# A change to a kernel

A Trainium2 kernel in raw Bass. Each change is traced through the code before it is run; then its result is given, and at the end why.

## The inputs

The reference program's inputs, by name, type and shape:

~~~text
x: float32 [8, 256, 256]
ctx_1024: float32 [8, 256, 256]
mask_BxSxS2_ik1: int32 [8, 256, 256]
L0_xattn_Wq: float32 [256, 256]
L0_xattn_bq: float32 [256]
L0_xattn_Wk: float32 [256, 256]
L0_xattn_bk: float32 [256]
L0_xattn_Wv: float32 [256, 256]
L0_xattn_bv: float32 [256]
L0_xattn_Wo: float32 [256, 256]
L0_xattn_bo: float32 [256]
L0_ffn_router_W: float32 [256, 8]
L0_ffn_router_b: float32 [8]
L0_ffn_W1: float32 [8, 256, 1024]
L0_ffn_b1: float32 [8, 1024]
L0_ffn_W2: float32 [8, 1024, 256]
L0_ffn_b2: float32 [8, 256]
L1_xattn_w_q: float32 [1024, 256]
L1_xattn_w_k: float32 [1024, 256]
L1_xattn_w_v: float32 [1024, 256]
L1_xattn_w_o: float32 [256, 1024]
L1_ffn_gate_w: float32 [8, 256]
L1_ffn_w1: float32 [8, 1024, 256]
L1_ffn_w2: float32 [8, 256, 1024]
L1_ffn_w3: float32 [8, 1024, 256]
L2_ffn_CB: float32 [256, 256]
L2_ffn_SCB: float32 [256]
L2_ffn_bias: float32 [256]
L3_xattn_Wq: float32 [256, 256]
L3_xattn_bq: float32 [256]
L3_xattn_Wk: float32 [256, 256]
L3_xattn_bk: float32 [256]
L3_xattn_Wv: float32 [256, 256]
L3_xattn_bv: float32 [256]
L3_ffn_w1: float32 [1024, 256]
L3_ffn_conv_w: float32 [1024, 1, 3]
L3_ffn_conv_b: float32 [1024]
L3_ffn_w2: float32 [256, 1024]
~~~

## The kernel

This version passes the check below. Parts that the changes do not touch are left out, as marked.

~~~python
from contextlib import ExitStack, contextmanager
import concourse.bass as bass
from concourse import mybir
F32 = mybir.dt.float32
F32R = mybir.dt.float32r
BF16 = mybir.dt.bfloat16
I32 = mybir.dt.int32
U32 = mybir.dt.uint32
ALU = mybir.AluOpType
ACT = mybir.ActivationFunctionType
AX = mybir.AxisListType
P = 128
B, S, D = 8, 256, 256
DK = D // P
TT = B * S // P
TB = S // P
# ... lines 17 to 21 left out
NEG = -float(2 ** 100)
# ... lines 23 to 40 left out
def layer_norm(nc, top, tag, x, xt, ident, first=None, router=None):
    SLOTS = 2
    with top.stage() as ctx:
        def sb(name, shape, dt=F32):
            return ctx.enter_context(nc.sbuf_tensor(tag + name, shape, dt))
# ... lines 46 to 55 left out
        if router:
            @block.sync
            def _(sp):
                rows = router[3].rearrange("(n p) d -> p n d", p=P)
                sp.dma_start(rows, router[4][:, :].unsqueeze(1).to_broadcast([P, rows.shape[1], D])
# ... lines 61 to 63 left out
        def _(dve):
            if first:
                dve.wait_ge(first, 16)
# ... lines 67 to 79 left out
            dve.tensor_scalar(mean[:, :], total[:, :], 0.5, None, ALU.mult).then_inc(comb, 1)
            dve.wait_ge(comb, 7)
            dve.wait_ge(rooted, 1)
            dve.reciprocal(guess[:, :], root[:, :]).then_inc(comb, 1)
            dve.wait_ge(comb, 8)
            dve.tensor_tensor(total[:, :], guess[:, :], guess[:, :], ALU.mult).then_inc(comb, 1)
            dve.wait_ge(comb, 9)
            dve.tensor_tensor(diff[:, :], total[:, :], vareps[:, :], ALU.mult).then_inc(comb, 1)
            dve.wait_ge(comb, 10)
            dve.tensor_scalar(total[:, :], diff[:, :], -0.5, 1.5, ALU.mult, ALU.add).then_inc(comb, 1)
            dve.wait_ge(comb, 11)
            dve.tensor_tensor(rstd[:, :], guess[:, :], total[:, :], ALU.mult).then_inc(comb, 1)
            dve.wait_ge(comb, 12)
            for b in range(B):
                if b >= SLOTS and not router:
                    dve.wait_ge(transposed, b - SLOTS + 1)
                for t in range(b * TB, (b + 1) * TB):
                    dve.tensor_scalar(xn[:, t if router else t % (SLOTS * TB), :], x[:, t, :], mean[:, t:t + 1],
                                      rstd[:, t:t + 1], ALU.subtract, ALU.mult).then_inc(normed, 1)
        @block.tensor
        def _(pe):
            def logits(b):
                pe.wait_ge(evacuated, b + 1)
                for t in range(b * TB, (b + 1) * TB):
                    for k in range(DK):
                        mm = pe.matmul(lg[:, t * E:(t + 1) * E], xt[:, k, t * P:(t + 1) * P], router[0][:, k, :],
                                       start=(k == 0), stop=(k == DK - 1))
                return mm
            for b in range(B):
                if b >= SLOTS:
                    pe.wait_ge(evacuated, b - SLOTS + 1)
                for t in range(TB):
                    pe.wait_ge(normed, b * TB + t + 1)
                    row = b * TB + t
                    for k in range(DK):
                        mm = pe.transpose(tp[:, b % SLOTS, k, t * P:(t + 1) * P],
                                          xn[:, row if router else row % (SLOTS * TB), k * P:(k + 1) * P], ident[:, :])
                mm.then_inc(transposed, 1)
                if router and b >= 1:
                    logits(b - 1)
            if router:
                logits(B - 1).then_inc(logits_done, 1)
        @block.scalar
        def _(act):
            act.wait_ge(comb, 6)
            act.activation(root[:, :], vareps[:, :], ACT.Sqrt).then_inc(rooted, 1)
            for b in range(B):
                act.wait_ge(transposed, b + 1)
                act.activation(xt[:, :, b * S:(b + 1) * S], tp[:, b % SLOTS, :, :], ACT.Copy).then_inc(evacuated, 1)
            if router:
                act.wait_ge(logits_done, 1)
                act.activation(router[1][:, :, :], lg[:, 0:TT * E].rearrange("p (t e) -> p t e", t=TT), ACT.Copy
                               ).then_inc(logits_out, 1)
def attention0(nc, top, x, xt, io, consts):
    G, NG, W = 4, H // 4, 32
    U = H // 2
    HB = P // D0
    HALF, ROWS = P // 2, 3 * D0
    AHEAD = U + 1
    PARTS = ((0, 0, 1), (0, 1, 0))
    LAND = 16 * len(PARTS[0]) * DK
    ST, SC, OB, MB = 0, 2, 4, 6
    with top.stage() as ctx:
        def sb(name, shape, dt=F32):
            return ctx.enter_context(nc.sbuf_tensor("a0_" + name, shape, dt))
        wq, wk, wv = (sb(n, [P, DK, D]) for n in ("wq", "wk", "wv"))
        wo = sb("wo", [P, NG, D])
        bqk = sb("bqk", [P, 2, DK])
        bv = sb("bv", [P, D])
        sel = sb("sel", [P, P])
        ctxT = sb("ctxT", [P, 2, DK, S])
        mask, maskT = sb("mask", [P, TB, S], I32), sb("maskT", [P, TB, S], I32)
        neg, negT = sb("neg", [P, 3, TB, S], BF16), sb("negT", [P, 3, TB, S], BF16)
        part = sb("part", [P, 2, 2, DK, S], F32R)
# ... lines 154 to 159 stand in the diff
        rrow = sb("rrow", [P, NG, S])
        oraw, onorm = sb("oraw", [P, NG, S]), sb("onorm", [P, NG, S])
        ps = ctx.enter_context(nc.psum_tensor("a0_ps", [P, 8, 512], F32))
        O = ps[:, OB:OB + 2, :].rearrange("p a (c n) -> p (a c) n", c=2)
        (qk_in, v_in, out_in, ctx_in0, ctx_in1, mask_in, set_done, ones_set, q_proj, k_proj, v_proj, q_high, k_high, q_low, k_low,
         q_stacked, v_out, neg_ready, s_ready, max_done, mt_ready, mhi_done, mlo_done, mrow_landed, st_ready,
         exp_done, pv_done, o_out, sums_landed, recip_landed, l_ready, recip_done, norm_done, wo_ready, resid_done) = (
             top.semaphore("a0_" + n) for n in (
                 "qk_in", "v_in", "out_in", "ctx_in0", "ctx_in1", "mask_in", "set_done", "ones_set", "q_proj", "k_proj", "v_proj",
                 "q_high", "k_high", "q_low", "k_low", "q_stacked", "v_out", "neg_ready", "s_ready", "max_done",
                 "mt_ready", "mhi_done", "mlo_done", "mrow_landed", "st_ready", "exp_done", "pv_done", "o_out",
                 "sums_landed", "recip_landed", "l_ready", "recip_done", "norm_done", "wo_ready", "resid_done"))
        k_stacked = top.for_indirect("a0_k_stacked")
        ctx_in = (ctx_in0, ctx_in1)
        block = ctx.enter_context(nc.Block())
        def is_batch(b):
            return 0 <= b < B
        def is_unit(m):
            return 0 <= m < B * U
        def bank(m):
            return ST if m < AHEAD and m % 2 else SC
        def to_stack(engine, w, n, b):
            for t, which in enumerate(PARTS[w]):
                if which == n:
                    for j in range(DK):
                        engine.dma_start((qs, ks)[w][j * HALF + t * D0:j * HALF + (t + 1) * D0, b % 3, :, :].bitcast(F32),
                                         part[:, n, w, j, :].bitcast(F32)).then_inc((q_stacked, k_stacked)[w], 16)
        steps = range(-2 * U, B * U + 6)
        @block.sync
        def _(sp):
            def load_ctx(b):
                if b >= 2:
                    sp.wait_ge(v_proj, b - 1)
                sp.dma_start(ctxT[:, b % 2, :, :], io["ctxT"][b].rearrange("(k p) s -> p k s", p=P)
                             ).then_inc(ctx_in[b % 2], 16)
            def load_mask(b):
                if b >= 1:
                    sp.wait_ge(neg_ready, b)
                sp.dma_start(mask[:, :, :], io["mask"][b].rearrange("(t p) s -> p t s", p=P)).then_inc(mask_in, 16)
                sp.dma_start(maskT[:, :, :], io["maskT"][b].rearrange("(t p) s -> p t s", p=P)).then_inc(mask_in, 16)
            def stack(b):
                if b >= 3:
                    sp.wait_ge(st_ready, (b - 2) * U)
                sp.wait_ge(q_high, b + 1)
                to_stack(sp, 0, 0, b)
                sp.wait_ge(q_low, b + 1)
                to_stack(sp, 0, 1, b)
            def shift_rows(b):
                sp.wait_ge(mlo_done, b + 1)
                for n in range(2):
                    for j in range(2):
                        row = j * HALF + ROWS + n
                        sp.dma_start(qs[row:row + 1, b % 3, :, :].bitcast(F32), mpart[j * U:(j + 1) * U, n, :].bitcast(F32)
                                     ).then_inc(mrow_landed, 16)
            sp.dma_start(bqk[:, :, :], io["a0_bqk"]).then_inc(qk_in, 16)
            for dst, name in ((wq, "a0_wq"), (wk, "a0_wk")):
                sp.dma_start(dst[:, :, :], io[name].rearrange("k p n -> p k n")).then_inc(qk_in, 16)
            load_ctx(0)
            load_mask(0)
            for i in range(-2, B):
                if is_batch(i + 2):
                    stack(i + 2)
                if i == -2:
                    sp.dma_start(wv[:, :, :], io["a0_wv"].rearrange("k p n -> p k n")).then_inc(v_in, 16)
                    sp.dma_start(bv[:, :], io["a0_bv"]).then_inc(v_in, 16)
                    load_ctx(1)
                    sp.dma_start(wo[:, :, :], io["a0_wo"].rearrange("k p n -> p k n")).then_inc(out_in, 16)
                    sp.dma_start(sel[:, :], io["a0_sel"]).then_inc(out_in, 16)
                if is_batch(i + 3):
                    load_mask(i + 3)
                if is_batch(i + 3) and i + 3 >= 2:
                    load_ctx(i + 3)
                if is_batch(i + 1):
                    shift_rows(i + 1)
        @block.tensor
        def _(pe):
            def project(w, which, src, done):
                for c in range(DK):
                    for k in range(DK):
                        mm = pe.matmul(ps[:, MB + which, c * S:(c + 1) * S], w[:, k, c * P:(c + 1) * P], src[k],
                                       start=(k == 0), stop=(k == DK - 1))
                mm.then_inc(done, 1)
            def queries(b):
                if b == 0:
                    pe.wait_ge(qk_in, 16 * 3)
                if b >= 4:
                    pe.wait_ge(resid_done, b - 3)
                project(wq, 0, [xt[:, k, b * S:(b + 1) * S] for k in range(DK)], q_proj)
            def keys(b):
                pe.wait_ge(ctx_in[b % 2], 16 * (b // 2 + 1))
                if b >= 1:
                    pe.wait_ge(v_out, b)
                project(wk, 1, [ctxT[:, b % 2, k, :] for k in range(DK)], k_proj)
            def values(b):
                pe.wait_ge(k_low, b + 1)
                if b == 0:
                    pe.wait_ge(v_in, 16 * 2)
                if b >= 3:
                    pe.wait_ge(norm_done, 2 * (b - 2))
                for t in range(TB):
                    for k in range(DK):
                        mm = pe.matmul(ps[:, MB + 1, t * S:(t + 1) * S], ctxT[:, b % 2, k, t * P:(t + 1) * P], wv[:, k, :],
                                       start=(k == 0), stop=(k == DK - 1))
                mm.then_inc(v_proj, 1)
            def shut(first, which, b):
                for j in range(2):
# ... lines 266 to 289 stand in the diff
                if is_unit(m):
# ... lines 291 to 301 stand in the diff
                    pe.wait_ge(o_out, 2 * (b - 1) + 1)
                for t in range(TB):
                    mm = pe.transpose(ps[0:H, OB, t * P:(t + 1) * P], top_s[:, t, :, :].rearrange("p j u -> p (j u)"),
                                      consts["ident"][:, :])
                mm.then_inc(mt_ready, 1)
            def weigh(b, n):
                pe.wait_ge(exp_done, b * U + (2 * n + 2))
                if n == 0:
                    pe.wait_ge(v_out, b + 1)
                    pe.wait_ge(mlo_done, b + 1)
                    if b == 0:
                        pe.wait_ge(ones_set, 2)
                if n == NG // 2 and b >= 1:
                    pe.wait_ge(o_out, 2 * b)
                for t in range(TB):
                    for g in range(G):
                        mm = pe.matmul(O[W * g:W * (g + 1), n, :], V[:, b % 3, t, G * n + g, :],
                                       pT[:, n % 2, g, t, :], start=(t == 0), stop=(t == TB - 1))
                mm.then_inc(pv_done, 1)
            def spread_sums(b):
                made = min(b + 4, B)
                if b == 0:
                    pe.wait_ge(out_in, 16 * 2)
                pe.wait_ge(recip_landed, (b + 1) * (16 * G))
                pe.wait_ge(q_low, made)
                pe.wait_ge(k_low, made)
                if b + 3 >= B:
                    pe.wait_ge(v_out, B)
                for c in range(2):
                    pe.matmul(ps[:, MB + c, :], sel[:, :], rrow[:, 2 * c:2 * c + 2, :].rearrange("p a n -> p (a n)"),
                              start=True, stop=True).then_inc(l_ready, 1)
            def output(b, t):
                if t == 0:
                    pe.wait_ge(norm_done, b * 2 + 2)
                for n in range(NG):
                    mm = pe.matmul(ps[:, MB, t * S:(t + 1) * S], onorm[:, n, t * P:(t + 1) * P], wo[:, n, :],
                                   start=(n == 0), stop=(n == NG - 1))
                if t == TB - 1:
                    mm.then_inc(wo_ready, 1)
            for k in steps:
                i, u = k // U, k % U
                scores(k)
                if u == 0 and is_batch(i + 2):
                    queries(i + 2)
                if u == 1 and is_batch(i + 2):
                    keys(i + 2)
                if u == 3 and is_batch(i - 1):
                    spread_sums(i - 1)
                if u in (2, 4, 6) and is_batch(i):
                    weigh(i, u // 2 - 1)
                if u in (4, 5) and is_batch(i - 1):
                    output(i - 1, u - 4)
                if u == 6 and is_batch(i + 1):
                    turn_maxima(i + 1)
                if u == 7 and is_batch(i + 2):
                    values(i + 2)
                if u == 7 and is_batch(i):
                    weigh(i, NG - 1)
        @block.gpsimd
        def _(pool):
            def stack(b):
                if b >= 3:
                    pool.wait_ge(st_ready, (b - 2) * U)
                pool.wait_ge(k_high, b + 1)
                to_stack(pool, 1, 0, b)
                pool.wait_ge(k_low, b + 1)
                to_stack(pool, 1, 1, b)
            pool.memset(ks[:, :, :, :].bitcast(F32), 1.0).then_inc(set_done, 1)
            pool.wait_ge(set_done, 1)
            for b in range(B):
                stack(b)
        @block.scalar
        def _(act):
            act.wait_ge(qk_in, 16 * 3)
            def high(b, n, proj, done):
                act.wait_ge(proj, b + 1)
                if b >= 1:
                    act.wait_ge((q_stacked, k_stacked)[n], b * LAND)
                for c in range(DK):
                    a = act.activation(part[:, 0, n, c, :], ps[:, MB + n, c * S:(c + 1) * S], ACT.Identity,
                                       bias=bqk[:, n, c:c + 1])
                a.then_inc(done, 1)
            def exps(k):
                b, u = k // U, k % U
                act.wait_ge(st_ready, k + 1)
                if k >= 4:
                    act.wait_ge(pv_done, k // 2 - 1)
                act.activation(pT[:, u // 2 % 2, 2 * (u % 2):2 * (u % 2) + 2, :, :].rearrange("p j t n -> p j (t n)"),
                               ps[:, ST:ST + 2, :], ACT.Exp, scale=float(D0) ** -0.5).then_inc(exp_done, 1)
            def split_maxima(b):
                act.wait_ge(mt_ready, b + 1)
                if b >= 1:
                    act.wait_ge(mrow_landed, b * 64)
                act.mul(mpart[:, 0, :], ps[0:H, OB, 0:S], -1.0).then_inc(mhi_done, 1)
            def turn_sums(b):
                act.wait_ge(o_out, b * 2 + 2)
                for g in range(G):
                    act.dma_start(sums[g * W:(g + 1) * W, :], oraw[g * W + D0:g * W + D0 + 1, :, :]
                                 ).then_inc(sums_landed, 16)
            def spread_rows(b):
                act.wait_ge(recip_done, b + 1)
                for g in range(G):
                    act.dma_start(rrow[g * W + D0:g * W + D0 + 1, :, :], recip[g * W:(g + 1) * W, :]
                                 ).then_inc(recip_landed, 16)
            for k in steps:
                i, u = k // U, k % U
                if is_unit(k):
                    exps(k)
                if u == 0 and is_batch(i - 1):
                    turn_sums(i - 1)
                if u == 2 and is_batch(i - 1):
                    spread_rows(i - 1)
                if u == 0 and is_batch(i + 2):
                    high(i + 2, 0, q_proj, q_high)
                if u == 1 and is_batch(i + 2):
                    high(i + 2, 1, k_proj, k_high)
                if u == 6 and is_batch(i + 1):
                    split_maxima(i + 1)
        @block.vector
        def _(dve):
            dve.memset(V[:, :, :, :, :], 0.0).then_inc(ones_set, 1)
            dve.memset(rrow[:, :, :], 0.0).then_inc(ones_set, 1)
            dve.wait_ge(ones_set, 2)
            dve.memset(V[:, :, :, :, D0:D0 + 1].rearrange("p s t h w -> p (s t) h w"), 1.0).then_inc(ones_set, 1)
            dve.wait_ge(qk_in, 16 * 3)
            def prepare(b):
                dve.wait_ge(mask_in, b * 32 + 32)
                if b >= 3:
                    dve.wait_ge(st_ready, (b - 2) * U)
                dve.tensor_scalar(neg[:, b % 3, :, :], mask[:, :, :], 0.0, NEG, ALU.is_equal, ALU.mult)
                dve.tensor_scalar(negT[:, b % 3, :, :], maskT[:, :, :], 0.0, NEG, ALU.is_equal, ALU.mult
                                  ).then_inc(neg_ready, 1)
            def low(b, n, ready, done):
                dve.wait_ge(ready, b + 1)
                for c in range(DK):
                    a = dve.scalar_tensor_tensor(out=part[:, 1, n, c, :], in0=ps[:, MB + n, c * S:(c + 1) * S],
                                                 scalar=bqk[:, n, c:c + 1], in1=part[:, 0, n, c, :],
                                                 op0=ALU.add, op1=ALU.subtract)
                a.then_inc(done, 1)
            def add_bias(b):
                dve.wait_ge(v_proj, b + 1)
                if b == 0:
                    dve.wait_ge(v_in, 16 * 2)
                if b >= 3:
                    dve.wait_ge(pv_done, (b - 2) * NG)
                dve.tensor_tensor(V[:, b % 3, :, :, 0:D0], ps[:, MB + 1, :].rearrange("p (t h w) -> p t h w", t=TB, h=H),
                                  bv[:, :].rearrange("p (h w) -> p h w", h=H).unsqueeze(1).to_broadcast([P, TB, H, D0]),
                                  ALU.add).then_inc(v_out, 1)
            def maximum(m):
# ... lines 451 to 459 stand in the diff
                                         op0=ALU.mult, op1=ALU.subtract).then_inc(mlo_done, 1)
            def take_out(b, c):
                dve.wait_ge(pv_done, b * NG + 2 * c + 2)
                if b >= 1:
                    dve.wait_ge(norm_done, b * 2)
                    dve.wait_ge(sums_landed, b * (16 * G))
                dve.tensor_copy(oraw[:, 2 * c:2 * c + 2, :].rearrange("p a n -> p (a n)"), ps[:, OB + c, :]
                                ).then_inc(o_out, 1)
            def reciprocals(b):
                dve.wait_ge(sums_landed, (b + 1) * (16 * G))
                if b >= 1:
                    dve.wait_ge(recip_landed, b * (16 * G))
                dve.reciprocal(recip[:, :], sums[:, :]).then_inc(recip_done, 1)
            def normalise(b):
                for c in range(2):
                    dve.wait_ge(l_ready, b * 2 + c + 1)
                    if b >= 1:
                        dve.wait_ge(wo_ready, b)
                    dve.tensor_tensor(onorm[:, 2 * c:2 * c + 2, :].rearrange("p a n -> p (a n)"),
                                      oraw[:, 2 * c:2 * c + 2, :].rearrange("p a n -> p (a n)"), ps[:, MB + c, :],
                                      ALU.mult).then_inc(norm_done, 1)
            def residual(b):
                dve.wait_ge(wo_ready, b + 1)
                xs = x[:, b * TB:(b + 1) * TB, :]
                dve.tensor_tensor(xs, ps[:, MB, :].rearrange("p (t d) -> p t d", t=TB), xs, ALU.add
                                  ).then_inc(resid_done, 1)
# ... lines 486 to 491 stand in the diff
                if u == 1 and is_batch(i + 2):
                    low(i + 2, 1, k_high, k_low)
                if u == 1 and is_batch(i - 1):
                    reciprocals(i - 1)
                if u == 2 and is_batch(i + 2):
                    prepare(i + 2)
                if u == 3 and is_batch(i - 1):
                    normalise(i - 1)
                if u == 4 and is_batch(i):
                    take_out(i, 0)
                if u == 5 and is_batch(i - 1):
                    residual(i - 1)
                if u == 6 and is_batch(i + 1):
                    split_maxima(i + 1)
                if u == 7 and is_batch(i + 2):
                    add_bias(i + 2)
                if u == 7 and is_batch(i):
                    take_out(i, 1)
def attention1(nc, top, x, xt, io, consts):
    U, W = H // 2, D1
    TRI = S + P
    SCORE, SHARE, TURN, VALUE, OUT = 2, 3, 4, 5, 10
    PASSES = ((0, 0), (1, 0), (0, 1))
    QK, OB, SB, TB_ = 0, 1, 2, 6
    with top.stage() as ctx:
        def sb(name, shape, dt=F32):
            return ctx.enter_context(nc.sbuf_tensor("a1_" + name, shape, dt))
        high = [sb("w%s_high" % n, [P, DK, H * W], F32R) for n in "qkv"] + [sb("wo_high", [P, U, D], F32R)]
        low = [sb("w%s_low" % n, [P, DK, H * W], F32R) for n in "qkv"] + [sb("wo_low", [P, U, D], F32R)]
        wq, wk, wv, wo = ((h[:, :, :], l[:, :, :]) for h, l in zip(high, low))
        ctx_raw = sb("ctx_raw", [P, 2, DK, S])
        src = sb("src", [P, 2, 2, 2, DK, S], F32R)
        qk = sb("qk", [P, 2, 2, 2, S], F32R)
        V = sb("V", [P, TB, H, W])
        work = sb("work", [P, 2 * 2 * 2 * TRI])
        top_s, bias, total, recip = (sb(n, [P, 2, TB, 2]) for n in ("top_s", "bias", "total", "recip"))
        prob, pT = (work[:, i * 4 * TRI:(i + 1) * 4 * TRI].rearrange("p (s i n) -> p s i n", s=2, i=2)
                    for i in range(2))
        in_V = V[:, :, :, :].rearrange("p t h w -> p (t h w)")
        raw = [r.rearrange("p (a n) -> p a n", a=w.shape[1])
               for r, w in zip((in_V, work[:, 0:DK * H * W]) * 2, high)]
        o = [sb("o_" + n, [P, 2 * U, S], F32R) for n in ("high", "low")]
        ps = ctx.enter_context(nc.psum_tensor("a1_ps", [P, 8, 512], F32))
        o_ps = ps[:, TB_:TB_ + 2, TRI:TRI + P]
        (wq_in, wk_in, wv_in, wo_in, wq_high, wk_high, wv_high, wo_high, wq_split, wk_split, wv_split, wo_split,
         ctx_in0, ctx_in1, src_high, src_split, qk_proj, v_proj, qk_high, qk_low,
         v_out, s_ready, max_done, bias_done, exp_done, recip_done, shares_done, t_ready, t_out0, t_out1, pv_done,
         o_high, o_low, wo_ready, resid_done) = (
             top.semaphore("a1_" + n) for n in (
                 "wq_in", "wk_in", "wv_in", "wo_in", "wq_high", "wk_high", "wv_high", "wo_high", "wq_split",
                 "wk_split", "wv_split", "wo_split", "ctx_in0", "ctx_in1", "src_high", "src_split",
                 "qk_proj", "v_proj", "qk_high", "qk_low", "v_out", "s_ready",
                 "max_done", "bias_done", "exp_done", "recip_done", "shares_done", "t_ready", "t_out0", "t_out1",
                 "pv_done", "o_high", "o_low", "wo_ready", "resid_done"))
        ctx_in = (ctx_in0, ctx_in1)
        block = ctx.enter_context(nc.Block())
        def every_step(engine, step):
            for n in range(OUT):
                step(0, n)
            with engine.Fori(0, B // 2 - 1) as pair:
                for n in range(OUT, OUT + 2 * U):
                    step(pair, n)
            for n in range(OUT + (B - 2) * U, OUT + B * U):
                step(0, n)
        def is_unit(n):
            return 0 <= n < B * U
        def upto(pair, n, each=1, of=1):
            return pair * (2 * U // of * each) + (n + 1) * each
        @block.sync
        def _(sp):
            def load(b, s):
                sp.dma_start(ctx_raw[:, s, :, :], io["ctxT"][bass.ds(b, 1)].rearrange("b (k p) s -> p (b k) s", p=P)
                             ).then_inc(ctx_in[s], 16)
# ... lines 565 to 576 left out
        def _(pe):
            pe.sem_inc(wo_ready, 12)
            def three(out, left, right, start=True, stop=True):
                todo = [(a, b, c) for a, b in PASSES for c in range(len(left[0]))]
                for i, (a, b, c) in enumerate(todo):
                    mm = pe.matmul(out, left[a][c], right[b][c], start=start and i == 0,
# ... lines 583 to 598 left out
            def output(pair, m):
# ... lines 600 to 605 left out
                for c in (c0, c0 + 1):
                    mm = three(ps[:, OB, t * S:(t + 1) * S],
# ... lines 608 to 610 left out
            def turn(pair, u):
# ... lines 612 to 618 left out
                for i in range(2):
                    for n in range(3):
                        mm = pe.transpose(ps[:, TB_ + i, n * P:(n + 1) * P], prob[:, s, i, n * P:(n + 1) * P],
                                          consts["ident"][:, :])
                mm.then_inc(t_ready, 1)
            def scores(pair, u):
# ... lines 625 to 629 left out
                for i in range(2):
                    for t in range(TB):
                        diagonal = t * (S + P)
                        pe.matmul(ps[:, SB + 2 * s + i, diagonal:diagonal + P], consts["identb"][:, :],
                                  consts["tri"][:, 0, :], start=(t == 0), stop=False, skip_group_check=True)
                pe.wait_ge(qk_low, upto(pair, u))
                for t in range(TB):
                    for n, (a, b) in enumerate(PASSES):
                        for i in range(2):
                            r = slice(i * W, (i + 1) * W)
                            mm = pe.matmul(ps[:, SB + 2 * s + i, t * S:(t + 1) * S],
                                           qk[r, s, a, 0, t * P:(t + 1) * P], qk[r, s, b, 1, :], start=False, stop=(n == len(PASSES) - 1),
                                           skip_group_check=True)
                mm.then_inc(s_ready, 1)
            def project(pair, u):
# ... lines 645 to 652 left out
                for which, w in enumerate((wq, wk)):
                    mm = three(ps[:, QK, which * S:(which + 1) * S],
# ... lines 655 to 657 left out
            def project_values(pair, u):
# ... lines 659 to 663 left out
                for t in range(TB):
                    three(ps[:, SB + t, :],
# ... lines 666 to 675 left out
        def _(act):
# ... lines 677 to 688 left out
            def turned(pair, u):
# ... lines 690 to 692 left out
                act.activation(pT[:, u % 2, 0, :], ps[:, TB_, 0:TRI], ACT.Copy).then_inc(t_out0, 1)
            def exps(pair, u):
                s = u % 2
                act.wait_ge(s_ready, upto(pair, u))
# ... lines 697 to 702 left out
                for i in range(2):
                    for t in range(TB):
                        act.activation(prob[:, s, i, t * P:(P if t == 0 else TRI)],
                                       ps[:, SB + 2 * s + i, t * S:(t * S + P * (t + 1))], ACT.Exp,
                                       bias=bias[:, s, t, i:i + 1], scale=float(D1) ** -0.5,
                                       accum_out=total[:, s, t, i:i + 1]).then_inc(exp_done, 1)
            def value_half(pair, u):
# ... lines 710 to 714 left out
                act.activation(V[:, 0, 8 * (u // 4 % 2):8 * (u // 4 % 2) + 8, :],
                               ps[:, SB, :].rearrange("p (h w) -> p h w", w=W), ACT.Copy).then_inc(v_out, 1)
            def parts(pair, u):
                s = u % 2
                act.wait_ge(qk_proj, upto(pair, u))
                if u >= 2:
                    act.wait_ge(s_ready, upto(pair, u - 2))
                act.activation(qk[:, s, 0, :, :].rearrange("p a n -> p (a n)"), ps[:, QK, :], ACT.Copy
# ... lines 723 to 736 left out
        def _(dve):
# ... lines 738 to 754 left out
            def residual(pair, u):
                dve.wait_ge(wo_ready, 12 + upto(pair, u))
                xs = x[:, bass.ds(pair * (2 * TB) + u // U * TB, TB), :]
                dve.tensor_tensor(xs, ps[:, OB, :].rearrange("p (t d) -> p t d", t=TB), xs, ALU.add
                                  ).then_inc(resid_done, 1)
            def turned(pair, u):
# ... lines 761 to 763 left out
                dve.tensor_copy(pT[:, u % 2, 1, :], ps[:, TB_ + 1, 0:TRI]).then_inc(t_out1, 1)
            def maxima(pair, u):
                s = u % 2
                dve.wait_ge(s_ready, upto(pair, u))
# ... lines 768 to 770 left out
                for t in range(TB):
                    dve.tensor_reduce(top_s[:, s, t, :], ps[:, SB + 2 * s:SB + 2 * s + 2, t * S:t * S + P * (t + 1)], AX.X, ALU.max
                                      ).then_inc(max_done, 1)
                dve.wait_ge(max_done, upto(pair, u, 2))
                dve.tensor_scalar(bias[:, s, :, :], top_s[:, s, :, :], -float(D1) ** -0.5, None, ALU.mult
                                  ).then_inc(bias_done, 1)
            def value_half(pair, u):
# ... lines 778 to 780 left out
                dve.tensor_copy(V[:, 1, 8 * (u // 4 % 2):8 * (u // 4 % 2) + 8, :],
                                ps[:, SB + 1, :].rearrange("p (h w) -> p h w", w=W)).then_inc(v_out, 1)
# ... lines 783 to 788 left out
            def parts(pair, u):
                s = u % 2
                dve.wait_ge(qk_high, upto(pair, u))
                dve.tensor_tensor(qk[:, s, 1, :, :].rearrange("p a n -> p (a n)"), ps[:, QK, :],
# ... lines 793 to 842 left out
def gates0(nc, top, logits, hot, weight, consts):
    with top.stage() as ctx:
        def sb(name, shape, dt=F32):
            return ctx.enter_context(nc.sbuf_tensor("g0_" + name, shape, dt))
# ... lines 847 to 860 left out
        def _(dve):
            step = chained(dve, chain)
            step(dve.tensor_tensor(lb[:, :, :], logits[:, :, :], over_t(bias), ALU.add))
            step(dve.tensor_reduce(m[:, :], lb[:, :, :], AX.X, ALU.max))
            dve.tensor_tensor(lb[:, :, :], lb[:, :, :], over_e(m), ALU.subtract).then_inc(shifted, 1)
            dve.wait_ge(exped, 1)
            step(dve.tensor_reduce(s[:, :], ex[:, :, :], AX.X, ALU.add))
            step(dve.reciprocal(r[:, :], s[:, :]))
            step(dve.tensor_tensor(pr[:, :, :], ex[:, :, :], over_e(r), ALU.mult))
            step(dve.tensor_reduce(weight[:, :], pr[:, :, :], AX.X, ALU.max))
            step(dve.tensor_tensor(eq[:, :, :], pr[:, :, :], over_e(weight), ALU.is_equal))
            step(dve.tensor_tensor(eq[:, :, :], eq[:, :, :], over_t(rank), ALU.mult))
            step(dve.tensor_reduce(s[:, :], eq[:, :, :], AX.X, ALU.max))
# ... lines 874 to 876 left out
def gates1(nc, top, logits, hot1, hot2, m1, m2, consts):
    with top.stage() as ctx:
# ... lines 879 to 883 left out
        def _(dve):
            step = chained(dve, chain)
            def first_hot(out, values, largest):
# ... lines 887 to 889 left out
                step(dve.tensor_reduce(s[:, :], out[:, :, :], AX.X, ALU.max))
                step(dve.tensor_tensor(out[:, :, :], out[:, :, :], over_experts(s), ALU.is_equal))
            step(dve.tensor_reduce(m1[:, :], logits[:, :, :], AX.X, ALU.max))
            first_hot(hot1, logits, m1)
            step(dve.scalar_tensor_tensor(out=rest[:, :, :], in0=hot1[:, :, :], scalar=NEG, in1=logits[:, :, :],
                                          op0=ALU.mult, op1=ALU.add))
            step(dve.tensor_reduce(m2[:, :], rest[:, :, :], AX.X, ALU.max))
            first_hot(hot2, rest, m2)
def shares1(nc, top, logits, hot1, m1, m2, r1, r2, ctx):
    def sb(name):
        return ctx.enter_context(nc.sbuf_tensor("s1_" + name, [P, TT, E], F32))
# ... lines 901 to 907 left out
    def vector_work(dve):
        step = chained(dve, chain)
        def share(r, m, ex, dropped):
# ... lines 911 to 918 left out
            step(dve.tensor_reduce(s[:, :], keep[:, :, :], AX.X, ALU.add))
# ... lines 920 to 929 left out
def dispatch(nc, top, tag, xn, hots, dest, table, NT, xs, consts, meanwhile=None):
    with top.stage() as ctx:
        def sb(name, shape, dt=F32):
            return ctx.enter_context(nc.sbuf_tensor(tag + name, shape, dt))
# ... lines 934 to 953 left out
        def _(dve):
# ... lines 955 to 973 left out
            step(dve.tensor_reduce(tiles[:, :], over[:, :, :], AX.X, ALU.add))
# ... lines 975 to 987 left out
            for c in range(K):
                step(dve.tensor_tensor(mine[:, :, :], pos[:, :, :], hots[c][:, :, :], ALU.mult))
                step(dve.tensor_reduce(destf[:, c, :], mine[:, :, :], AX.X, ALU.add))
# ... lines 991 to 994 left out
            step(dve.tensor_reduce(tabf[:, 2:], past[:, :, :], AX.X, ALU.add))
# ... lines 996 to 1013 left out
def expert_tiles(nc, top, tag, xs, ys, table, NT, io, consts, gated):
# ... lines 1015 to 1017 left out
    with top.stage() as ctx:
        def sb(name, shape, dt=F32):
            return ctx.enter_context(nc.sbuf_tensor(tag + name, shape, dt))
# ... lines 1021 to 1031 left out
        py = ctx.enter_context(nc.psum_tensor(tag + "py", [P, 2, 512], F32))
# ... lines 1033 to 1197 left out
def linear_attention(nc, top, x, xt, io):
    with top.stage() as ctx:
        def sb(name, shape, dt=F32):
            return ctx.enter_context(nc.sbuf_tensor("a2_" + name, shape, dt))
# ... lines 1202 to 1261 left out
def scaled_linear(nc, top, x, xt, io):
    with top.stage() as ctx:
        def sb(name, shape, dt=F32):
            return ctx.enter_context(nc.sbuf_tensor("f2_" + name, shape, dt))
        cb = sb("cb", [P, DK, D])
        scb, scale, bias = (sb(n, [P, D]) for n in ("scb", "scale", "bias"))
# ... lines 1268 to 1299 left out
        def _(dve):
# ... lines 1301 to 1304 left out
            dve.tensor_scalar(scale[:, :], scb[:, :], 1.0 / 127.0, None, ALU.mult).then_inc(scaled, 1)
            dve.wait_ge(scaled, 1)
            with dve.Fori(0, B // 2) as pair:
                for s in range(2):
# ... lines 1309 to 1311 left out
                    dve.tensor_tensor(o1[:, s, :, :], po[:, s, :, :],
                                      scale[:, :].unsqueeze(1).to_broadcast([P, TB, D]), ALU.mult).then_inc(o1_done, 1)
# ... lines 1314 to 1320 left out
def attention3(nc, top, x, xt, io, consts):
    with top.stage() as ctx:
        def sb(name, shape, dt=F32):
            return ctx.enter_context(nc.sbuf_tensor("a3_" + name, shape, dt))
# ... lines 1325 to 1330 left out
        top_s, shift, l, rl = (sb(n, [P, TB]) for n in ("top_s", "shift", "l", "rl"))
        pr, pT = sb("pr", [P, TB, S]), sb("pT", [P, TB, S])
        bank = [ctx.enter_context(nc.psum_tensor(f"a3_{n}", [P, 2, S], F32)) for n in ("q", "k", "v", "s", "t", "o")]
        pq, pk, pv, pS, pt, po = bank
        (weights, ctx_loaded, q_proj, k_proj, v_proj, q_out, k_out, v_out, s_ready, max_done, shift_done,
         exp_done, t_ready, t_out, l_done, o_ready, resid_done) = (
            top.semaphore("a3_" + n) for n in (
                "weights", "ctx_loaded", "q_proj", "k_proj", "v_proj", "q_out", "k_out", "v_out", "s_ready",
                "max_done", "shift_done", "exp_done", "t_ready", "t_out", "l_done", "o_ready", "resid_done"))
# ... lines 1340 to 1355 left out
        def _(pe):
# ... lines 1357 to 1377 left out
            def batch(b, last):
# ... lines 1379 to 1385 left out
                mm.then_inc(s_ready, 1)
# ... lines 1387 to 1409 left out
        def _(act):
# ... lines 1411 to 1416 left out
            def batch(b, last):
                act.wait_ge(shift_done, b + 1)
                act.wait_ge(l_done, b + 1)
                for q in range(TB):
                    act.activation(pr[:, q, :], pS[:, q, :], ACT.Exp, bias=shift[:, q:q + 1],
                                   scale=float(D) ** -0.5, accum_out=l[:, q:q + 1]).then_inc(exp_done, 1)
# ... lines 1423 to 1427 left out
        def _(dve):
# ... lines 1429 to 1440 left out
            def batch(b, last):
                dve.wait_ge(s_ready, b + 1)
                dve.tensor_reduce(top_s[:, :], pS[:, :, :], AX.X, ALU.max).then_inc(max_done, 1)
                dve.wait_ge(max_done, b + 1)
                dve.tensor_scalar(shift[:, :], top_s[:, :], -float(D) ** -0.5, None, ALU.mult).then_inc(shift_done, 1)
# ... lines 1446 to 1463 left out
def bit_ffn(nc, top, x, ident, io, consts, out):
    BANKS = 3
    with top.stage() as ctx:
        def sb(name, shape, dt=F32):
            return ctx.enter_context(nc.sbuf_tensor("f3_" + name, shape, dt))
# ... lines 1469 to 1471 left out
        asum, unit, scale = sb("asum", [P, 2]), sb("unit", [P, 2]), sb("scale", [P, 2])
# ... lines 1473 to 1478 left out
        amax, amaxc, rec, qs, qr = (sb(n, [P, TB]) for n in ("amax", "amaxc", "rec", "qs", "qr"))
# ... lines 1480 to 1525 left out
        def _(dve):
# ... lines 1527 to 1544 left out
            for n, (w, w_in) in enumerate(((w1, w1_in), (w2, w2_in))):
                dve.wait_ge(w_in, 16)
                dve.tensor_reduce(asum[:, n:n + 1], w[:, :], AX.X, ALU.add, apply_absolute_value=True
# ... lines 1548 to 1557 left out
            step(dve.reciprocal(scale[:, :], unit[:, :]))
            step(dve.tensor_scalar(wa[:, :], w1[:, :], scale[:, 0:1], -1.0, ALU.mult, ALU.max))
# ... lines 1560 to 1568 left out
            def token_scale(pair, b, k):
                if k == 0:
                    dve.wait_ge(xn_done, upto(pair, 2 * b + 1, 2))
                    ins = dve.tensor_reduce(amax[:, :], xn[:, :, :], AX.X, ALU.max, apply_absolute_value=True)
# ... lines 1573 to 1578 left out
                if k == 3:
                    ins = dve.tensor_scalar(qs[:, :], rec[:, :], 127.0, None, ALU.mult)
# ... lines 1581 to 1602 left out
            def tile_scale(pair, b, t, k):
                i = TB * b + t
                c = slice(t, t + 1)
                if k == 0:
                    dve.wait_ge(s_turned, upto(pair, i, TB))
                    dve.tensor_reduce(sax[:, c], pn[:, :], AX.X, ALU.max, apply_absolute_value=True
# ... lines 1609 to 1654 left out
        def _(act):
# ... lines 1656 to 1661 left out
            def rounded(pair, b):
                for t in range(TB):
# ... lines 1664 to 1666 left out
                    act.activation(q1[:, t, :], xn[:, t, :], ACT.Identity, bias=magic[:, 0:1], scale=qs[:, t:t + 1]
# ... lines 1668 to 1673 left out
            def middle_tap(pair, b, f):
# ... lines 1675 to 1680 left out
                act.activation(y[:, f, :], ph[:, f % BANKS, 1:S + 1], ACT.Identity, bias=cb[:, f:f + 1],
                               scale=cwu[:, f, 1:2]).then_inc(y0_done, 1)
# ... lines 1683 to 1711 left out
        def _(pool):
            pool.wait_ge(wchain, 2)
            pool.tensor_scalar(wb[:, :], w2[:, :], scale[:, 1:2], -1.0, ALU.mult, ALU.max).then_inc(w2_near, 1)
# ... lines 1715 to 1802 left out
def build(nc, io, out, sublayers=8, first=0):
    with ExitStack() as top:
        def sb(name, shape, dt=F32):
            return top.enter_context(nc.sbuf_tensor(name, shape, dt))
# ... lines 1807 to 1825 left out
        with nc.Block() as block:
# ... lines 1827 to 1840 left out
            def _(dve):
# ... lines 1842 to 1845 left out
                dve.tensor_scalar(tri[:, :, :], trif[:, :, :], NEG, None, ALU.mult).then_inc(consts_made, 1)
        if first <= 0 < sublayers:
            layer_norm(nc, stages, "n0_", x, xt, ident, first=x_loaded)
            attention0(nc, stages, x, xt, io, consts)
        if first <= 1 < sublayers:
# ... lines 1851 to 1856 left out
        if first <= 2 < sublayers:
            layer_norm(nc, stages, "n2_", x, xt, ident)
            attention1(nc, stages, x, xt, io, consts)
        if first <= 3 < sublayers:
# ... lines 1861 to 1867 left out
        if first <= 4 < sublayers:
            layer_norm(nc, stages, "n4_", x, xt, ident)
            linear_attention(nc, stages, x, xt, io)
        if first <= 5 < sublayers:
            layer_norm(nc, stages, "n5_", x, xt, ident)
            scaled_linear(nc, stages, x, xt, io)
        if first <= 6 < sublayers:
# ... lines 1875 to 1885 left out
def lay_out(i):
# ... lines 1887 to 1889 left out
    def rows(a):
# ... lines 1891 to 1904 left out
    io["a0_bv"] = rows(f["L0_xattn_bv"])
# ... lines 1906 to 1918 left out
    io["thr"] = rows(np.arange(TT, dtype=np.float32) * P)
    io["index"] = rows(np.arange(2 * TT + E, dtype=np.float32))
    io["rank"] = rows(np.arange(E, 0, -1).astype(np.float32))
    io["f0_rw"], io["f0_rb"] = f["L0_ffn_router_W"], rows(f["L0_ffn_router_b"])
    io["f0_w1"], io["f0_b1"] = f["L0_ffn_W1"], f["L0_ffn_b1"].reshape(E, FT, P).transpose(2, 0, 1)
    io["f0_w2"], io["f0_b2"] = f["L0_ffn_W2"], rows(f["L0_ffn_b2"].reshape(-1)).reshape(P, E, D)
    io["f1_rw"] = t(f["L1_ffn_gate_w"])
    io["f1_w1"], io["f1_w3"], io["f1_w2"] = t(f["L1_ffn_w1"]), t(f["L1_ffn_w3"]), t(f["L1_ffn_w2"])
    io["f2_cb"], io["f2_scb"], io["f2_bias"] = t(f["L2_ffn_CB"]), rows(f["L2_ffn_SCB"]), rows(f["L2_ffn_bias"])
# ... lines 1928 to 1930 left out
    io["a3_bv"] = rows(f["L3_xattn_bv"])
# ... lines 1932 to 1945 left out
~~~

## The check

Each version is built for the chip and then run in the instruction-level simulator with its race detector on. The run must end, and the outputs must be finite and agree with the reference within bounds. A version can fail by a data race, a semaphore race, a deadlock, NaN or inf, wrong values, a read of memory that it has not written, or a refusal by the build. The simulator fills memory that was never written with NaN and refuses most reads of bytes that still belong to an earlier tile.

## Change 1, to the kernel above

~~~diff
--- before.py
+++ after.py
@@ -154,6 +154,7 @@
         qs, ks = sb("qs", [P, 3, U, S], F32R), sb("ks", [P, 3, U, S], F32R)
         V = sb("V", [P, 3, TB, H, W])
         top_s = sb("top_s", [P, TB, 2, U])
+        shut_s = sb("shut_s", [P, 2, TB, S])
         mpart = sb("mpart", [H, 2, S], F32R)
         pT = sb("pT", [P, 2, G, TB, S])
         sums, recip = sb("sums", [P, NG * S // W]), sb("recip", [P, NG * S // W])
@@ -266,24 +267,23 @@
                     for t in range(TB):
                         pe.matmul(ps[:, first + j, t * S:(t + 1) * S], consts["identb"][:, :], which[:, b % 3, t, :],
                                   start=(t == 0), stop=False, skip_group_check=True)
-            def pairs(first, left, right, rows, b, u):
+            def pairs(first, left, right, rows, b, u, opens):
                 for t in range(TB):
                     for j in range(2):
                         r = slice(j * HALF, j * HALF + rows)
                         mm = pe.matmul(ps[:, first + j, t * S:(t + 1) * S], left[r, b % 3, u, t * P:(t + 1) * P],
-                                       right[r, b % 3, u, :], start=False, stop=True, skip_group_check=True)
+                                       right[r, b % 3, u, :], start=opens and t == 0, stop=True, skip_group_check=True)
                 return mm
             def scores(k):
                 m = k + AHEAD
                 if is_unit(m):
-                    if m % U == 0:
-                        pe.wait_ge(neg_ready, m // U + 1)
                     if m >= AHEAD:
                         pe.wait_ge(max_done, m)
                     elif m >= 2:
                         pe.wait_ge(max_done, m - 1)
-                    shut(bank(m), neg, m // U)
                 if is_unit(k):
+                    if k % U == 0:
+                        pe.wait_ge(neg_ready, k // U + 1)
                     if k >= 1:
                         pe.wait_ge(exp_done, k)
                     shut(ST, negT, k // U)
@@ -291,11 +291,11 @@
                     if m % U == 0:
                         pe.wait_ge(q_stacked, (m // U + 1) * LAND)
                         pe.wait_ge(k_stacked, (m // U + 1) * LAND)
-                    pairs(bank(m), qs, ks, ROWS, m // U, m % U).then_inc(s_ready, 1)
+                    pairs(bank(m), qs, ks, ROWS, m // U, m % U, True).then_inc(s_ready, 1)
                 if is_unit(k):
                     if k % U == 0:
                         pe.wait_ge(mrow_landed, (k // U + 1) * 64)
-                    pairs(ST, ks, qs, ROWS + 2, k // U, k % U).then_inc(st_ready, 1)
+                    pairs(ST, ks, qs, ROWS + 2, k // U, k % U, False).then_inc(st_ready, 1)
             def turn_maxima(b):
                 pe.wait_ge(max_done, b * U + U)
                 if b >= 1:
@@ -451,9 +451,15 @@
                 dve.wait_ge(s_ready, m + 1)
                 if m % U == 0 and m:
                     dve.wait_ge(mt_ready, m // U)
-                dve.tensor_reduce(top_s[:, :, :, m % U].rearrange("p t j -> p j t"),
-                                  ps[:, bank(m):bank(m) + 2, :].rearrange("p j (t k) -> p j t k", t=TB),
-                                  AX.X, ALU.max).then_inc(max_done, 1)
+                if m:
+                    dve.wait_ge(max_done, m)
+                for j in range(2):
+                    for t in range(TB):
+                        a = dve.tensor_tensor_reduce(out=shut_s[:, j, t, :], in0=ps[:, bank(m) + j, t * S:(t + 1) * S],
+                                                     in1=neg[:, m // U % 3, t, :], scale=1.0, scalar=2 * NEG,
+                                                     op0=ALU.add, op1=ALU.max,
+                                                     accum_out=top_s[:, t, j, m % U:m % U + 1])
+                a.then_inc(max_done, 1)
             def split_maxima(b):
                 dve.wait_ge(mhi_done, b + 1)
                 dve.scalar_tensor_tensor(out=mpart[:, 1, :], in0=ps[0:H, OB, 0:S], scalar=-1.0, in1=mpart[:, 0, :],
@@ -486,6 +492,8 @@
             for k in steps:
                 i, u = k // U, k % U
                 if is_unit(k + AHEAD):
+                    if (k + AHEAD) % U == 0:
+                        dve.wait_ge(neg_ready, (k + AHEAD) // U + 1)
                     maximum(k + AHEAD)
                 if u == 0 and is_batch(i + 2):
                     low(i + 2, 0, q_high, q_low)
~~~

### Trace

1. Hunks in order.
- SBUF tensor `shut_s` is added: [P, 2, TB, S] F32, 2·2·256·4 = 4096 bytes per partition.
- `pairs` gains `opens`. `scores` drops `shut(bank(m), neg, ...)` and its `neg_ready` wait, and gains a `neg_ready` wait at `k % U == 0` before `shut(ST, negT, ...)`. Banks ST = 0,1 and SC = 2,3 are touched.
- The calls pass `True` for `bank(m)` and `False` for ST.
- `maximum` replaces one `tensor_reduce` by four `tensor_tensor_reduce`, reading PSUM and `neg` and writing `shut_s` and `top_s`. It also waits on `max_done`.
- The vector loop waits on `neg_ready` before the first unit of each batch.

2. Sizes. `G = 4`, `W = 32` and the sum row at `g * W + D0` fit H = 16, D0 = 16, U = 8, NG = 4, ROWS = 48, AHEAD = 9. The printed stage tensors total: weights 10240, bv and sel 1536, ctxT 4096, masks 4096, neg pair 6144, part 8192, qs and ks 49152, V 12288, top_s 128, mpart 2048, pT 16384, sums and recip 256, rrow 4096, oraw and onorm 8192, bqk 16. That is 126864, and 130960 with `shut_s`. x and xt would add 32768, giving about 160 KiB against roughly 208 KiB. The remaining constants are left out, but 4 KiB of growth is small beside a gap near 48 KiB.

3. Does bank `m` still open correctly without the mask matmul? In `pairs`, t=0 j=0 is `start=True` on bank first+0 and t=0 j=1 is `start=True` on bank first+1. Then t=1 is `start=False` at columns 256..511 of each. The Trainium skill's PSUM page says a first_mm matmul clears the bits of the whole 2 KiB bank over the written quadrants, and a matmul without it overwrites where the bit is clear. Output is 128 partitions, so all quadrants are cleared, and t=1 overwrites. No second start falls into the same bank, since the start is tied to t == 0 and each j has its own bank. Each half is written by one matmul over 48 rows, so nothing else must accumulate.

4. Is ST still seeded? `shut(ST, negT, k // U)` starts each bank at t=0, and `pairs(..., False)` gives `start=False` everywhere, so it adds as before. The interposed start matmuls of unit m go to `bank(m)`. For k ≥ 0, m ≥ 9 and `bank(m)` = SC, so they clear banks 2,3 only and leave the open groups in banks 0,1 intact.

5. Is a bank overwritten before its maximum is read? m=2 waits `max_done` ≥ 1, covering m=0 in SC. m=3 waits 2, covering m=1 in ST. m=8 waits 7, covering m=6. m=9 waits 9, covering m=8. Later m waits m. At k=0 `shut(ST)` follows the wait for 9, which covers m=7, the last ST user among the maxima. `max_done` still rises once per unit, since only the final `a.then_inc` carries it, so the constants in `turn_maxima` (`b * U + U`) and `scores` agree. The vector queue is strict FIFO; the last of the four completing follows the first three, all of one form and length.

6. Row tiles: for `bank(m)`, j=0 uses rows 0..47 and j=1 rows 64..111. Could two row tiles meet in one bank? Each j writes its own bank, so concurrent tiles land in distinct banks. The `pairs` of the new version issues no pairing of differing row tiles into one bank, since t=0 and t=1 of the same j use the same rows.

7. The new vector instruction. `in0` is ps[:, bank+j, t*256:(t+1)*256], [P, 256] F32. `in1` is neg[:, b%3, t, :], [P, 256] BF16 in SBUF. `out` is shut_s[:, j, t, :], [P, 256]. `accum_out` is [P, 1]. Only one tensor input is in PSUM, so the one-PSUM-input rule holds, and only one is in SBUF, so the cross-quadrant hang condition cannot arise. The destination is SBUF F32. The Trainium skill does not give this operation's `scale`/`scalar` semantics; read by name, it forms (in0 + in1)·1.0 and folds the max from 2·NEG = -2^101.

8. Is the value the same? Formerly the bank held neg + score. An unmasked column now gives score + 0, and a masked one -2^100 + score, which rounds to -2^100 in fp32. The floor -2^101 lies below both, so it never wins, even for a wholly masked row, where the maximum is -2^100 as before. NEG is a power of two, exact in BF16. Indices: the old output was top_s[p, t, j, u] rearranged to j, t; the new one writes top_s[:, t, j, u] from bank j, half t. Mask tile t holds query rows t*128.., matching the left operand `t * P:(t + 1) * P`. All 32 columns of `top_s` are written per batch before `turn_maxima`.

9. Who writes `neg` before its first read by `maximum`? `prepare(b)` runs at i=b-2, u=2, that is k=8b-14. The first maximum of batch b is at k=8b-9. For b=0 these are -14 and -9; b=1: -6 and -1; b=7: 42 and 47. The loop then waits `neg_ready` ≥ b+1, a value already issued by the same engine, so there is no cycle. The increment sits on the `negT` write, which follows the `neg` write in the FIFO. That closes the same-engine read-after-write that the DRAIN warning concerns.

10. Is `neg` overwritten while read? `prepare(3)` rewrites slot 0 after `st_ready` ≥ 8. The scores for k=7 come after PE waited `max_done` ≥ 16, which covers units 0..7. For b=7 the wait is 40; at k=39 PE waited `max_done` ≥ 48, beyond batch 4's last unit 39. So every read of the old slot has completed.

11. `shut_s` and `top_s` reuse: each unit rewrites the same four `shut_s` slots. `if m: dve.wait_ge(max_done, m)` waits for the whole previous unit, and within a unit the slots differ. `shut_s` has no reader. `top_s` at a new batch waits `mt_ready` ≥ m//U, after the transposes read it. At m=8 that is 1, from `turn_maxima(0)` at k=-2, issued before m=8 is reached at k=-1.

12. Did the removed PE wait order anything else? It held PE until `neg_ready` ≥ b+1 at k=8b-9. `negT` is its only remaining PE operand, read at k=8b behind the new wait. Another candidate is bank 6: `queries(1)` at k=-8 has no wait of its own, while `low(0, 0)` reads bank 6. PE at k=-9 waited `q_stacked` ≥ LAND, and SP issues the last of the DMAs that LAND counts only after `q_low`, so the read is over. `queries(2)` and `queries(3)` have the same cover at k=-1 and k=7; b ≥ 4 waits `resid_done`. Bank 7: `keys(b)` waits `v_out`, and `values(b)` waits `k_low`. OB: `turn_maxima(0)` has no earlier user, and `weigh(0, 0)` waits `mlo_done`. Nothing leaned on the removed wait alone.

13. Deadlock: PE at k=8b waits for `prepare(b)`, issued fourteen steps earlier on the vector queue. That needs the mask, loaded after `neg_ready` ≥ b, and `st_ready` ≥ 8(b-2), reached before k=8(b-2)+2. Neither depends on PE at k=8b.

14. No fault was found. The riskiest new access is the vector read of `neg`, closed by `dve.wait_ge(neg_ready, (k + AHEAD) // U + 1)` on one side and by `st_ready` behind PE's `max_done` wait on the other. The remaining doubt is the unprinted definition of `tensor_tensor_reduce`. The forecast is a pass.

Verdict before the run: it passes the check (chance of passing: 84 in 100).

### Result

The version passed the check. It also gave the right result on a Trainium2 chip.

## Why change 1 passed

A near version failed with a data race:

~~~text
RaceCondition: Single-core race (core 0)
WRITE(a0_shut_s) without proper synchronization with prior op WRITE(a0_shut_s) which is DVE instruction #58, but this WRITE is only synchronized with DVE instructions through #57.
Prior Instruction I-2368 : DVE TENSOR_TENSOR_REDUCE_ADD_MAX wait:S[a0_s_ready]>=1 out=[dt.float32@a0_shut_s_set:[[256, 128], [1, 256]], dt.float32@a0_top_s_set:[[32, 128], [1, 1]]] in=[dt.float32@a0_ps_set+1024:[[4096, 128], [1, 256]], dt.bfloat16@a0_neg_set:[[1536, 128], [1, 256]], -2535301200456459000000000000000, 1] isa_opcode=174 verify=True op_name=TENSOR_TENSOR_REDUCE_ADD_MAX rd1_en=True subdim=0 shape=CustomDveShape.TTSS imm2=0.0 row=1 perf_max=0 stateful=False 
[cut]
~~~

From that version to this one:

~~~diff
--- before.py
+++ after.py
@@ -155,5 +155,5 @@
         V = sb("V", [P, 3, TB, H, W])
         top_s = sb("top_s", [P, TB, 2, U])
-        shut_s = sb("shut_s", [P, S])
+        shut_s = sb("shut_s", [P, 2, TB, S])
         mpart = sb("mpart", [H, 2, S], F32R)
         pT = sb("pT", [P, 2, G, TB, S])
@@ -452,7 +452,9 @@
                 if m % U == 0 and m:
                     dve.wait_ge(mt_ready, m // U)
+                if m:
+                    dve.wait_ge(max_done, m)
                 for j in range(2):
                     for t in range(TB):
-                        a = dve.tensor_tensor_reduce(out=shut_s[:, :], in0=ps[:, bank(m) + j, t * S:(t + 1) * S],
+                        a = dve.tensor_tensor_reduce(out=shut_s[:, j, t, :], in0=ps[:, bank(m) + j, t * S:(t + 1) * S],
                                                      in1=neg[:, m // U % 3, t, :], scale=1.0, scalar=2 * NEG,
                                                      op0=ALU.add, op1=ALU.max,
~~~

Where it could most easily break is the scratch output `shut_s`, which nothing reads but which every `dve.tensor_tensor_reduce` writes. The near version had one [P, S] buffer, so consecutive reduces wrote the same bytes with no wait between them.

Its message reports a WRITE of `a0_shut_s` against a prior WRITE by DVE instruction #58, while the later one is synchronized only through #57. The printed prior instruction waits for `a0_s_ready` >= 1, reads PSUM at +1024 (bank 2, the start of SC) and writes `a0_top_s` at offset 0: unit 0, j=0, t=0. The later instruction is not printed; it is likely the next reduce, j=0, t=1.

The rule comes from the message: issue order on the vector queue does not count as ordering two writes to the same bytes. The VectorE page gives the same caution for a read after a write.

Two edits satisfy it. `out=shut_s[:, j, t, :]` gives the four reduces of a unit separate 1024-byte slots. `if m: dve.wait_ge(max_done, m)` makes each unit wait for the fourth reduce of the previous one, which carries the increment, before the slots are reused. PSUM still opens correctly, because `start=opens and t == 0` clears each bank once and `neg` is now added on the vector side.

The trace in hindsight. The forecast was right. Step 11 decided it: separate slots within a unit, and the `max_done` wait between units, close exactly the race that the near version met. Step 14 ranked the read of `neg` as the riskiest access, whereas the near version's run failed on `shut_s`; the passing version has a wait for both.

Recounted: 126864 and 130960 bytes, the steps 8b-14 and 8b-9 for `prepare` and the first maximum, and -2^101 as the floor, which the message prints as -2535301200456459000000000000000.

Step 7 read the meaning of `scale` and `scalar` from their names, and step 14 kept that as a doubt. The pass and the right result on a chip settle that the call is legal and gives the needed maximum.

To carry over. When one vector reduction is split into several instructions that must each write a full-size scratch output, check that output for write-after-write even if nothing reads it: separate slots inside a round, and a wait on the round's last increment before the slots are reused.
